# A change to a kernel

A Trainium2 kernel in Tile. Each change is traced through the code before it is run; then its result is given, and at the end why.

## The reference

~~~python
import numpy as np
import jax
import jax.numpy as jnp
def _softmax(x, axis=-1):
    return jax.nn.softmax(x, axis=axis)
def _gelu(x):
    return jax.nn.gelu(x, approximate=True)
def _silu(x):
    return jax.nn.silu(x)
def _sigmoid(x):
    return jax.nn.sigmoid(x)
def _layernorm(x, axis=-1, eps=1e-05):
    m = jnp.mean(x, axis=axis, keepdims=True)
    v = jnp.var(x, axis=axis, keepdims=True)
    return (x - m) / jnp.sqrt(v + eps)
def _scatter_add(tgt, idx, src, axis=0):
    return tgt.at[idx].add(src)
def _segment_sum(src, seg, n):
    return jax.ops.segment_sum(src, seg, n)
kernel_name = 'mk_sandwich_d1_jaxref_r8_e0248d'
def setup_inputs(seed: int=0):
    np.random.seed(seed)
    _w = jnp.asarray
    def _L0_attn_setup():
        import jax, jax.numpy as jnp
        import numpy as np
        B, T, C = (4, 512, 128)
        key = jax.random.key(seed)
        ks = jax.random.split(key, 6)
        s = 1.0 / np.sqrt(C)
        x = jax.random.normal(ks[0], (B, T, C), dtype=jnp.float32)
        Wi = jax.random.uniform(ks[1], (C, C), jnp.float32, -s, s)
        bi = jax.random.uniform(ks[2], (C,), jnp.float32, -s, s)
        Wr = jax.random.uniform(ks[3], (C, C), jnp.float32, -s, s)
        br = jax.random.uniform(ks[4], (C,), jnp.float32, -s, s)
        cap_lambda = jax.random.uniform(ks[5], (1,), jnp.float32, 0.9, 0.999)
        return {'x': x, 'Wi': Wi, 'bi': bi, 'Wr': Wr, 'br': br, 'cap_lambda': cap_lambda}
    _L0_attn_in = _L0_attn_setup()
    def _L0_ffn_setup():
        import jax, jax.numpy as jnp
        import numpy as np
        E = 32
        K = 4
        H = 128
        I = 96
        ROUTED_SCALING_FACTOR = 1.0
        key = jax.random.key(seed)
        k0, k1, k2, k3, k4, k5 = jax.random.split(key, 6)
        return {'hidden_states': jax.random.normal(k0, (1, 256, H), jnp.float32), 'gate_w': jax.random.normal(k1, (E, H), jnp.float32) * 0.02, 'w1': jax.random.normal(k2, (E, H, I), jnp.float32) * 0.02, 'w3': jax.random.normal(k3, (E, H, I), jnp.float32) * 0.02, 'w2': jax.random.normal(k4, (E, I, H), jnp.float32) * 0.02, 'e_bias': jax.random.normal(k5, (E,), jnp.float32) * 0.02}
    _L0_ffn_in = _L0_ffn_setup()
    _d = {'L0_attn_x': _L0_attn_in['x'], 'L0_attn_Wi': _L0_attn_in['Wi'], 'L0_attn_bi': _L0_attn_in['bi'], 'L0_attn_Wr': _L0_attn_in['Wr'], 'L0_attn_br': _L0_attn_in['br'], 'L0_attn_cap_lambda': _L0_attn_in['cap_lambda'], 'L0_ffn_gate_w': _L0_ffn_in['gate_w'], 'L0_ffn_w1': _L0_ffn_in['w1'], 'L0_ffn_w3': _L0_ffn_in['w3'], 'L0_ffn_w2': _L0_ffn_in['w2'], 'L0_ffn_e_bias': _L0_ffn_in['e_bias']}
    _x0 = _d['L0_attn_x']
    _d['L0_attn_x'] = jax.random.normal(jax.random.fold_in(jax.random.key(seed), 1), (16, 256, 128), dtype=_x0.dtype)
    del _x0
    return _d
def reference(L0_attn_x, L0_attn_Wi, L0_attn_bi, L0_attn_Wr, L0_attn_br, L0_attn_cap_lambda, L0_ffn_gate_w, L0_ffn_w1, L0_ffn_w3, L0_ffn_w2, L0_ffn_e_bias):
    def _L0_attn_ref(x, Wi, bi, Wr, br, cap_lambda):
        import jax, jax.numpy as jnp
        import numpy as np
        B, T, C = (4, 512, 128)
        it = jax.nn.sigmoid(jnp.einsum('btc,dc->btd', x, Wi) + bi)
        rt = jax.nn.sigmoid(jnp.einsum('btc,dc->btd', x, Wr) + br)
        at = jnp.exp(-8.0 * jax.nn.softplus(cap_lambda) * rt)
        gx = jnp.sqrt(1.0 - at ** 2) * (it * x)
        def step(h, inp):
            a, g = inp
            h = a * h + g
            return (h, h)
        _, ys = jax.lax.scan(step, jnp.zeros((x.shape[0], x.shape[2]), x.dtype), (jnp.swapaxes(at, 0, 1), jnp.swapaxes(gx, 0, 1)))
        return jnp.swapaxes(ys, 0, 1)
    def _L0_ffn_ref(hidden_states, gate_w, w1, w3, w2, e_bias):
        import jax, jax.numpy as jnp
        import numpy as np
        E = 32
        K = 4
        H = 128
        I = 96
        ROUTED_SCALING_FACTOR = 1.0
        orig_shape = hidden_states.shape
        x = hidden_states.reshape(-1, orig_shape[-1])
        T = x.shape[0]
        router_logits = x @ gate_w.T
        scores = jax.nn.sigmoid(router_logits.astype(jnp.float32))
        _, topk_ids = jax.lax.top_k(scores + e_bias[None, :], K)
        topk_w = jnp.take_along_axis(scores, topk_ids, axis=1)
        topk_w = topk_w / jnp.sum(topk_w, axis=1, keepdims=True)
        combine = jnp.zeros((T, E), jnp.float32).at[jnp.arange(T)[:, None], topk_ids].add(topk_w)
        g = jnp.einsum('th,ehi->tei', x, w1)
        u = jnp.einsum('th,ehi->tei', x, w3)
        a = jax.nn.silu(g) * u * combine[:, :, None].astype(x.dtype)
        out = jnp.einsum('tei,eih->th', a, w2)
        out = out * ROUTED_SCALING_FACTOR
        return out.reshape(orig_shape)
    x = L0_attn_x
    x = x + _layernorm(_L0_attn_ref(_layernorm(x, axis=-1), L0_attn_Wi, L0_attn_bi, L0_attn_Wr, L0_attn_br, L0_attn_cap_lambda), axis=-1)
    x = x + _layernorm(_L0_ffn_ref(_layernorm(x, axis=-1), L0_ffn_gate_w, L0_ffn_w1, L0_ffn_w3, L0_ffn_w2, L0_ffn_e_bias), axis=-1)
    return x
_drawn_inputs = setup_inputs
def setup_inputs(seed=0):
    import zlib
    import numpy as np
    out = dict(_drawn_inputs(seed))
    spreads = {}
    factors = {'L0_attn_br': 4.451}
    for name, (base, spread) in spreads.items():
        noise = np.random.default_rng([zlib.crc32(name.encode()), seed]).standard_normal(out[name].shape)
        drawn = base * np.exp(spread * noise) if base else spread * noise
        out[name] = jnp.asarray(drawn.astype(out[name].dtype))
    for name, factor in factors.items():
        out[name] = (out[name] * factor).astype(out[name].dtype)
    return out
~~~

## The kernel

This version passes the check below.

~~~python
from contextlib import ExitStack
import concourse.bass as bass
import concourse.tile as tile
from concourse import mybir
from concourse.masks import make_identity
from concourse._compat import with_exitstack
F32 = mybir.dt.float32
BF16 = mybir.dt.bfloat16
AF = mybir.ActivationFunctionType
ALU = mybir.AluOpType
AX = mybir.AxisListType
P = 128
EPS = 1e-5
TOPK = 4
LAG = 2
@with_exitstack
def tile_gated_scan_then_moe(
    ctx: ExitStack,
    tc: tile.TileContext,
    x: bass.AP,
    Wi: bass.AP,
    bi: bass.AP,
    Wr: bass.AP,
    br: bass.AP,
    cap_lambda: bass.AP,
    gate_w: bass.AP,
    w1: bass.AP,
    w3: bass.AP,
    w2: bass.AP,
    e_bias: bass.AP,
    out: bass.AP,
):
    nc = tc.nc
    B, T, C = x.shape
    E, H, I = w1.shape
    NB = E * I // P
    TPC = 4
    CH = TPC * P
    NCHUNK = B * T // CH
    SEQS = CH // T
    assert C == P and H == P and E * I % P == 0 and CH % T == 0 and 3 * E <= P
    x_rows = x.rearrange("b t c -> (b t) c").rearrange("(n p) c -> p n c", p=P)
    out_rows = out.rearrange("b t c -> (b t) c").rearrange("(n p) c -> p n c", p=P)
    const = ctx.enter_context(tc.tile_pool(name="const", bufs=1))
    work = ctx.enter_context(tc.tile_pool(name="work", bufs=2))
    small = ctx.enter_context(tc.tile_pool(name="small", bufs=3))
    hid = ctx.enter_context(tc.tile_pool(name="hid", bufs=4))
    ps_f = ctx.enter_context(tc.tile_pool(name="ps_f", bufs=5, space=bass.MemoryType.PSUM))
    ps_o = ctx.enter_context(tc.tile_pool(name="ps_o", bufs=1, space=bass.MemoryType.PSUM))
    ps_m = ctx.enter_context(tc.tile_pool(name="ps_m", bufs=2, space=bass.MemoryType.PSUM))
    def misc_psum(name, dtype=F32):
        return ps_m.tile([P, CH], dtype, tag="misc", name=name)
    x_all = const.tile([P, NCHUNK * TPC, C], F32, name="x_all")
    w1_sb = const.tile([P, E, I], F32, name="w1_sb")
    w3_sb = const.tile([P, E, I], F32, name="w3_sb")
    w2_sb = const.tile([P, NB, H], F32, name="w2_sb")
    wi_in = const.tile([P, C], F32, name="wi_in")
    wr_in = const.tile([P, C], F32, name="wr_in")
    gw_in = const.tile([E, H], F32, name="gw_in")
    bi_sb = const.tile([P, 1], F32, name="bi_sb")
    br_sb = const.tile([P, 1], F32, name="br_sb")
    cap = const.tile([P, 1], F32, name="cap")
    eb = const.tile([P, 1, E], F32, name="eb")
    def load_x(c):
        nc.sync.dma_start(
            out=x_all[:, c * TPC : (c + 1) * TPC, :],
            in_=x_rows[:, c * TPC : (c + 1) * TPC, :],
        )
    load_x(0)
    nc.scalar.dma_start(out=wi_in, in_=Wi)
    nc.scalar.dma_start(out=wr_in, in_=Wr)
    nc.scalar.dma_start(out=cap, in_=cap_lambda.partition_broadcast(P))
    nc.scalar.dma_start(out=bi_sb, in_=bi.rearrange("(p o) -> p o", o=1))
    nc.scalar.dma_start(out=br_sb, in_=br.rearrange("(p o) -> p o", o=1))
    nc.scalar.dma_start(out=gw_in, in_=gate_w)
    nc.scalar.dma_start(out=eb[:, 0, :], in_=e_bias.partition_broadcast(P))
    w2_rows = w2.rearrange("e i h -> (e i) h").rearrange("(k p) h -> p k h", p=P)
    PIECES = 4
    for s in range(PIECES):
        es = slice(s * E // PIECES, (s + 1) * E // PIECES)
        ks = slice(s * NB // PIECES, (s + 1) * NB // PIECES)
        nc.sync.dma_start(out=w1_sb[:, es, :], in_=w1[es].rearrange("e h i -> h e i"))
        nc.scalar.dma_start(out=w3_sb[:, es, :], in_=w3[es].rearrange("e h i -> h e i"))
        nc.sync.dma_start(out=w2_sb[:, ks, :], in_=w2_rows[:, ks, :])
    for c in range(1, NCHUNK):
        load_x(c)
    w1_f = w1_sb.rearrange("h e i -> h (e i)")
    w3_f = w3_sb.rearrange("h e i -> h (e i)")
    ident = const.tile([P, P], F32, name="ident")
    make_identity(nc, ident)
    ident_b = const.tile([P, P], BF16, name="ident_b")
    make_identity(nc, ident_b)
    eps_t = const.tile([P, 1], F32, name="eps_t")
    nc.gpsimd.memset(eps_t, EPS)
    carry = const.tile([P, TPC, E], F32, name="carry")
    nc.gpsimd.memset(carry, 1.0)
    nc.gpsimd.memset(carry[:, :, 0:1], 0.0)
    spread = const.tile([3 * E, NB * P], BF16, name="spread")
    nc.gpsimd.memset(spread[0:E, :], 1.0)
    nc.gpsimd.affine_select(
        out=spread[0:E, :], in_=spread[0:E, :], compare_op=ALU.is_ge, fill=0.0,
        base=0, pattern=[[1, NB * P]], channel_multiplier=-I,
    )
    nc.gpsimd.affine_select(
        out=spread[0:E, :], in_=spread[0:E, :], compare_op=ALU.is_ge, fill=0.0,
        base=I - 1, pattern=[[-1, NB * P]], channel_multiplier=I,
    )
    nc.gpsimd.tensor_copy(spread[E : 2 * E, :], spread[0:E, :])
    nc.gpsimd.tensor_copy(spread[2 * E : 3 * E, :], spread[0:E, :])
    wiT = const.tile([P, C], F32, name="wiT")
    wrT = const.tile([P, C], F32, name="wrT")
    gwT = const.tile([P, E], F32, name="gwT")
    for dst, src, rows in ((wiT, wi_in, P), (wrT, wr_in, P), (gwT, gw_in, E)):
        pt = misc_psum("wT_ps")
        nc.tensor.transpose(pt[:, :rows], src, ident[:rows, :rows])
        nc.scalar.copy(dst, pt[:, :rows])
    decay = const.tile([P, 1], F32, name="decay")
    nabs = const.tile([P, 1], F32, name="nabs")
    nc.vector.tensor_scalar(nabs, cap, -1.0, None, ALU.mult)
    nc.vector.tensor_tensor(nabs, nabs, cap, ALU.min)
    y = const.tile([P, 1], F32, name="y")
    nc.scalar.activation(y, nabs, AF.Exp)
    u = const.tile([P, 1], F32, name="u")
    nc.vector.tensor_scalar(u, y, 1.0, None, ALU.add)
    um1 = const.tile([P, 1], F32, name="um1")
    nc.vector.tensor_scalar(um1, u, 1.0, None, ALU.subtract)
    isz = const.tile([P, 1], F32, name="isz")
    nc.vector.tensor_scalar(isz, um1, 0.0, None, ALU.is_equal)
    lnu = const.tile([P, 1], F32, name="lnu")
    nc.scalar.activation(lnu, u, AF.Ln)
    nc.vector.tensor_tensor(lnu, lnu, isz, ALU.add)
    nc.vector.tensor_tensor(um1, um1, isz, ALU.add)
    nc.vector.reciprocal(um1, um1)
    nc.vector.tensor_tensor(y, y, um1, ALU.mult)
    nc.vector.tensor_tensor(y, y, lnu, ALU.mult)
    nc.vector.tensor_scalar(decay, cap, 0.0, None, ALU.max)
    nc.vector.tensor_tensor(decay, decay, y, ALU.add)
    nc.vector.tensor_scalar(decay, decay, -8.0, None, ALU.mult)
    def layernorm(dst, src, name):
        stats = small.tile([P, TPC, 6], F32, tag="stats", name=f"st_{name}")
        mv = small.tile([P, TPC, 2], F32, tag="mv", name=f"mv_{name}")
        for j in range(TPC):
            nc.vector.bn_stats(stats[:, j, :], src[:, j, :])
        for j in range(TPC):
            nc.vector.bn_aggr(mv[:, j, :], stats[:, j, :])
        rstd = small.tile([P, TPC], F32, tag="rstd", name=f"rs_{name}")
        nc.scalar.activation(rstd, mv[:, :, 1], AF.Sqrt, bias=eps_t)
        yield
        nc.vector.reciprocal(rstd, rstd)
        for j in range(TPC):
            nc.vector.tensor_scalar(
                dst[:, j, :], src[:, j, :], mv[:, j, 0:1], rstd[:, j : j + 1],
                ALU.subtract, ALU.mult,
            )
        yield
    def swap(dst, src, name):
        pt = misc_psum(f"sw_{name}")
        for j in range(TPC):
            nc.tensor.transpose(pt[:, j * P : (j + 1) * P], src[:, j, :], ident)
        nc.scalar.copy(dst, pt)
        yield
    def mix(c, got):
        xc = x_all[:, c * TPC : (c + 1) * TPC, :]
        xn = work.tile([P, TPC, C], F32, tag="xn", name=f"xn_{c}")
        yield from layernorm(xn, xc, f"a{c}")
        xnT = work.tile([P, CH], F32, tag="xnT", name=f"xnT_{c}")
        yield from swap(xnT, xn, f"a{c}")
        gates = []
        for wT, b_sb, n in ((wiT, bi_sb, "i"), (wrT, br_sb, "r")):
            pg = misc_psum(f"p{n}_{c}")
            nc.tensor.matmul(pg, lhsT=wT, rhs=xnT, start=True, stop=True)
            gate = work.tile([P, CH], F32, tag=f"g{n}", name=f"g{n}_{c}")
            nc.scalar.activation(gate, pg, AF.Sigmoid, bias=b_sb)
            gates.append(gate)
        it, rt = gates
        yield
        nc.gpsimd.tensor_tensor(it, it, xnT, ALU.mult)
        at = work.tile([P, CH], F32, tag="at", name=f"at_{c}")
        nc.scalar.activation(at, rt, AF.Exp, scale=decay)
        yield
        root = work.tile([P, CH], F32, tag="root", name=f"root_{c}")
        nc.vector.scalar_tensor_tensor(root, at, -1.0, at, ALU.mult, ALU.mult)
        nc.vector.tensor_scalar(root, root, 1.0, 0.0, ALU.add, ALU.max)
        nc.scalar.activation(root, root, AF.Sqrt)
        yield
        nc.gpsimd.tensor_tensor(root, root, it, ALU.mult)
        yield
        hs = work.tile([P, TPC, P], F32, tag="hs", name=f"hs_{c}")
        hs_f = hs.rearrange("d n t -> d (n t)")
        for s in range(SEQS):
            ss = slice(s * T, (s + 1) * T)
            nc.vector.tensor_tensor_scan(
                hs_f[:, ss], at[:, ss], root[:, ss], 0.0, ALU.mult, ALU.add
            )
        yield
        pt = misc_psum(f"back_{c}")
        for j in range(TPC):
            nc.tensor.transpose(pt[:, j * P : (j + 1) * P], hs[:, j, :], ident)
        x1 = work.tile([P, TPC, C], F32, tag="x1", name=f"x1_{c}", bufs=3)
        yield from layernorm(x1, pt.rearrange("p (n c) -> p n c", n=TPC), f"b{c}")
        nc.gpsimd.tensor_tensor(x1, x1, xc, ALU.add)
        yield
        hn = work.tile([P, TPC, C], F32, tag="xn", name=f"hn_{c}")
        yield from layernorm(hn, x1, f"c{c}")
        hT = work.tile([P, CH], F32, tag="hT", name=f"hT_{c}")
        yield from swap(hT, hn, f"c{c}")
        pl = misc_psum(f"pl_{c}")
        for j in range(TPC):
            nc.tensor.matmul(
                pl[:, j * E : (j + 1) * E], lhsT=hT[:, j * P : (j + 1) * P], rhs=gwT,
                start=True, stop=True,
            )
        scores = small.tile([P, TPC, E], F32, tag="scores", name=f"sc_{c}")
        nc.scalar.activation(scores.rearrange("p n e -> p (n e)"), pl[:, : TPC * E], AF.Sigmoid)
        yield
        sel = small.tile([P, TPC, E], F32, tag="sel", name=f"sel_{c}")
        nc.vector.tensor_tensor(sel, scores, eb.to_broadcast([P, TPC, E]), ALU.add)
        top = small.tile([P, TPC, 8], F32, tag="top", name=f"top_{c}")
        for j in range(TPC):
            nc.vector.max(top[:, j, :], sel[:, j, :])
        least = top[:, :, TOPK - 1 : TOPK].to_broadcast([P, TPC, E])
        chosen = small.tile([P, TPC, E], F32, tag="chosen", name=f"ch_{c}")
        nc.vector.tensor_tensor(chosen, sel, least, ALU.is_gt)
        tied = small.tile([P, TPC, E], F32, tag="tied", name=f"tied_{c}")
        nc.vector.tensor_tensor(tied, sel, least, ALU.is_equal)
        room = small.tile([P, TPC, 1], F32, tag="room", name=f"room_{c}")
        nc.vector.tensor_reduce(room[:, :, 0], chosen, AX.X, ALU.add)
        nc.vector.tensor_scalar(room, room, -1.0, float(TOPK), ALU.mult, ALU.add)
        rank = small.tile([P, TPC, E], F32, tag="rank", name=f"rank_{c}")
        nc.vector.tensor_tensor_scan(
            rank.rearrange("p n e -> p (n e)"), carry.rearrange("p n e -> p (n e)"),
            tied.rearrange("p n e -> p (n e)"), 0.0, ALU.mult, ALU.add,
        )
        nc.vector.tensor_tensor(rank, rank, room.to_broadcast([P, TPC, E]), ALU.is_le)
        nc.vector.tensor_tensor(tied, tied, rank, ALU.mult)
        nc.vector.tensor_tensor(chosen, chosen, tied, ALU.add)
        yield
        comb = small.tile([P, TPC, E], F32, tag="comb", name=f"comb_{c}")
        nc.vector.tensor_tensor(comb, chosen, scores, ALU.mult)
        total = small.tile([P, TPC, 1], F32, tag="total", name=f"tot_{c}")
        nc.vector.tensor_reduce(total[:, :, 0], comb, AX.X, ALU.add)
        nc.vector.reciprocal(total, total)
        nc.vector.tensor_tensor(comb, comb, total.to_broadcast([P, TPC, E]), ALU.mult)
        parts = small.tile([P, TPC, 3, E], BF16, tag="parts", name=f"parts_{c}")
        nc.vector.tensor_copy(parts[:, :, 0, :], comb)
        nc.vector.tensor_tensor(comb, comb, parts[:, :, 0, :], ALU.subtract)
        nc.vector.tensor_copy(parts[:, :, 1, :], comb)
        nc.vector.tensor_tensor(parts[:, :, 2, :], comb, parts[:, :, 1, :], ALU.subtract)
        yield
        pc = misc_psum(f"pc_{c}", BF16)
        for j in range(TPC):
            nc.tensor.transpose(
                pc[: 3 * E, j * P : (j + 1) * P],
                parts[:, j, :, :].rearrange("p s e -> p (s e)"), ident_b,
            )
        combT = work.tile([3 * E, CH], BF16, tag="combT", name=f"combT_{c}")
        nc.scalar.copy(combT, pc[: 3 * E, :])
        got[c] = (x1, hT, combT)
        yield
    def finish(c, acc, x1):
        ffT = work.tile([P, TPC, P], F32, tag="ffT", name=f"ffT_{c}")
        nc.scalar.copy(ffT.rearrange("h n t -> h (n t)"), acc)
        yield
        pt = misc_psum(f"ff_{c}")
        for j in range(TPC):
            nc.tensor.transpose(pt[:, j * P : (j + 1) * P], ffT[:, j, :], ident)
        res = work.tile([P, TPC, C], F32, tag="res", name=f"res_{c}")
        yield from layernorm(res, pt.rearrange("p (n c) -> p n c", n=TPC), f"d{c}")
        nc.gpsimd.tensor_tensor(res, res, x1, ALU.add)
        nc.sync.dma_start(out=out_rows[:, c * TPC : (c + 1) * TPC, :], in_=res)
        yield
    def experts(c, hT, combT, beside):
        acc = ps_o.tile([P, CH], F32, tag="acc", name=f"acc_{c}")
        acts = {}
        def down(k):
            nc.tensor.matmul(
                acc, lhsT=w2_sb[:, k, :], rhs=acts.pop(k), start=(k == 0), stop=(k == NB - 1)
            )
        for k in range(NB):
            ks = slice(k * P, (k + 1) * P)
            pg = ps_f.tile([P, CH], F32, tag="f", name=f"pg_{c}_{k}")
            nc.tensor.matmul(pg, lhsT=w1_f[:, ks], rhs=hT, start=True, stop=True)
            pu = ps_f.tile([P, CH], F32, tag="f", name=f"pu_{c}_{k}")
            nc.tensor.matmul(pu, lhsT=w3_f[:, ks], rhs=hT, start=True, stop=True)
            pw = ps_f.tile([P, CH], F32, tag="f", name=f"pw_{c}_{k}")
            nc.tensor.matmul(pw, lhsT=spread[:, ks], rhs=combT, start=True, stop=True)
            if k >= LAG:
                down(k - LAG)
            a = hid.tile([P, CH], F32, tag="a", name=f"a_{c}_{k}")
            nc.scalar.activation(a, pg, AF.Silu)
            nc.vector.tensor_tensor(a, a, pu, ALU.mult)
            nc.vector.tensor_tensor(a, a, pw, ALU.mult)
            acts[k] = a
            next(beside, None)
        for k in range(NB - LAG, NB):
            down(k)
        return acc
    def in_turn(*generators):
        for g in generators:
            yield from g
    ready = {}
    for _ in mix(0, ready):
        pass
    last = None
    for c in range(NCHUNK):
        x1, hT, combT = ready.pop(c)
        todo = [finish(*last)] if last else []
        if c + 1 < NCHUNK:
            todo.append(mix(c + 1, ready))
        beside = in_turn(*todo)
        acc = experts(c, hT, combT, beside)
        for _ in beside:
            pass
        last = (c, acc, x1)
    for _ in finish(*last):
        pass
_INS = [
    "L0_attn_x", "L0_attn_Wi", "L0_attn_bi", "L0_attn_Wr", "L0_attn_br", "L0_attn_cap_lambda",
    "L0_ffn_gate_w", "L0_ffn_w1", "L0_ffn_w3", "L0_ffn_w2", "L0_ffn_e_bias",
]
_OUTS = [((16, 256, 128), "float32")]
def kernel(**inputs):
    import numpy as _np
    import concourse.bacc as _bacc
    import concourse.tile as _tile
    from concourse import mybir as _mybir
    from concourse.bass_utils import run_bass_kernel_spmd as _run
    nc = _bacc.Bacc("TRN2", target_bir_lowering=False, num_devices=1)
    arrays, args = {}, []
    for name in _INS:
        a = _np.ascontiguousarray(inputs[name])
        arrays[f"in_{name}_dram"] = a
        args.append(nc.dram_tensor(f"in_{name}_dram", a.shape, _mybir.dt.from_np(a.dtype), kind="ExternalInput").ap())
    for i, (shape, dtype) in enumerate(_OUTS):
        dt = _mybir.dt.from_np(_np.dtype(dtype))
        args.append(nc.dram_tensor(f"out_{i}_dram", shape, dt, kind="ExternalOutput").ap())
    with _tile.TileContext(nc) as tc:
        tile_gated_scan_then_moe(tc, *args)
    r = _run(nc, [arrays], core_ids=[0])
    got = tuple(r.results[0][f"out_{i}_dram"] for i in range(len(_OUTS)))
    return got[0]
~~~

## The check

Each version is built for the chip and then run in the instruction-level simulator with its race detector on. The run must end, and the outputs must be finite and agree with the reference within bounds. A version can fail by a data race, a semaphore race, a deadlock, NaN or inf, wrong values, a read of memory that it has not written, or a refusal by the build. The simulator fills memory that was never written with NaN and refuses most reads of bytes that still belong to an earlier tile. Tile gives a tile its slot at its first write; tiles of one tag take their slots in the order in which the code first writes them, while other ready work may be reordered; a deadlock over slots is found when the kernel is built. The race detector takes semaphore waits and drains, with what follows from them, as order. Queue order serves between TensorE's matmuls and transposes, except in the row-tile case below; on another engine it does not order a compute instruction's write after an earlier compute instruction's read, whatever the distance. It also counts as data races, when nothing orders them, two engines on one PSUM bank and 32-partition quadrant, reads included; two matmuls from different row tiles of one tiling mode into one bank and quadrant; and two Pool instructions in which different Q7 cores both read or both write the same 16 partitions, the cores being counted from each operand's start partition. A wait on an engine's compute instruction covers its earlier compute instructions. Most reads of SBUF or PSUM bytes last written under another tensor's name are refused, padding included.

## Change 1, to the kernel above

~~~diff
--- before.py
+++ after.py
@@ -6,13 +6,17 @@
 from concourse._compat import with_exitstack
 F32 = mybir.dt.float32
 BF16 = mybir.dt.bfloat16
+I32 = mybir.dt.int32
+U32 = mybir.dt.uint32
 AF = mybir.ActivationFunctionType
 ALU = mybir.AluOpType
 AX = mybir.AxisListType
+ET = mybir.EngineType
 P = 128
 EPS = 1e-5
-TOPK = 4
-LAG = 2
+K = 4
+NGROUP = 2
+NOWHERE = 1.0e6
 @with_exitstack
 def tile_gated_scan_then_moe(
     ctx: ExitStack,
@@ -33,27 +37,40 @@
     nc = tc.nc
     B, T, C = x.shape
     E, H, I = w1.shape
-    NB = E * I // P
+    N = B * T
     TPC = 4
     CH = TPC * P
-    NCHUNK = B * T // CH
+    TG = N // NGROUP
+    NC = TG // CH
+    NT = TG // P
     SEQS = CH // T
-    assert C == P and H == P and E * I % P == 0 and CH % T == 0 and 3 * E <= P
+    NB = TG * K // P + E - 1
+    RW = H + K + 1
+    QB = 4
+    assert C == P and H == P and CH % T == 0
     x_rows = x.rearrange("b t c -> (b t) c").rearrange("(n p) c -> p n c", p=P)
     out_rows = out.rearrange("b t c -> (b t) c").rearrange("(n p) c -> p n c", p=P)
+    rows_in = [
+        nc.dram_tensor(f"rows_in_{g}", (E * TG + E * P, RW), F32, kind="Internal").ap()
+        for g in range(NGROUP)
+    ]
+    rows_out = [
+        nc.dram_tensor(f"rows_out_{g}", (K * TG, H), F32, kind="Internal").ap()
+        for g in range(NGROUP)
+    ]
     const = ctx.enter_context(tc.tile_pool(name="const", bufs=1))
     work = ctx.enter_context(tc.tile_pool(name="work", bufs=2))
     small = ctx.enter_context(tc.tile_pool(name="small", bufs=3))
-    hid = ctx.enter_context(tc.tile_pool(name="hid", bufs=4))
-    ps_f = ctx.enter_context(tc.tile_pool(name="ps_f", bufs=5, space=bass.MemoryType.PSUM))
-    ps_o = ctx.enter_context(tc.tile_pool(name="ps_o", bufs=1, space=bass.MemoryType.PSUM))
+    blk = ctx.enter_context(tc.tile_pool(name="blk", bufs=3))
     ps_m = ctx.enter_context(tc.tile_pool(name="ps_m", bufs=2, space=bass.MemoryType.PSUM))
+    ps_t = ctx.enter_context(tc.tile_pool(name="ps_t", bufs=2, space=bass.MemoryType.PSUM))
+    ps_g = ctx.enter_context(tc.tile_pool(name="ps_g", bufs=2, space=bass.MemoryType.PSUM))
+    ps_y = ctx.enter_context(tc.tile_pool(name="ps_y", bufs=2, space=bass.MemoryType.PSUM))
     def misc_psum(name, dtype=F32):
         return ps_m.tile([P, CH], dtype, tag="misc", name=name)
-    x_all = const.tile([P, NCHUNK * TPC, C], F32, name="x_all")
-    w1_sb = const.tile([P, E, I], F32, name="w1_sb")
-    w3_sb = const.tile([P, E, I], F32, name="w3_sb")
-    w2_sb = const.tile([P, NB, H], F32, name="w2_sb")
+    x_all = const.tile([P, N // P, C], F32, name="x_all")
+    w13 = const.tile([P, E + 1, 2 * I], F32, name="w13")
+    w2_sb = const.tile([I, E + 1, H], F32, name="w2_sb")
     wi_in = const.tile([P, C], F32, name="wi_in")
     wr_in = const.tile([P, C], F32, name="wr_in")
     gw_in = const.tile([E, H], F32, name="gw_in")
@@ -74,39 +91,46 @@
     nc.scalar.dma_start(out=br_sb, in_=br.rearrange("(p o) -> p o", o=1))
     nc.scalar.dma_start(out=gw_in, in_=gate_w)
     nc.scalar.dma_start(out=eb[:, 0, :], in_=e_bias.partition_broadcast(P))
-    w2_rows = w2.rearrange("e i h -> (e i) h").rearrange("(k p) h -> p k h", p=P)
+    for c in range(1, N // CH):
+        load_x(c)
     PIECES = 4
     for s in range(PIECES):
         es = slice(s * E // PIECES, (s + 1) * E // PIECES)
-        ks = slice(s * NB // PIECES, (s + 1) * NB // PIECES)
-        nc.sync.dma_start(out=w1_sb[:, es, :], in_=w1[es].rearrange("e h i -> h e i"))
-        nc.scalar.dma_start(out=w3_sb[:, es, :], in_=w3[es].rearrange("e h i -> h e i"))
-        nc.sync.dma_start(out=w2_sb[:, ks, :], in_=w2_rows[:, ks, :])
-    for c in range(1, NCHUNK):
-        load_x(c)
-    w1_f = w1_sb.rearrange("h e i -> h (e i)")
-    w3_f = w3_sb.rearrange("h e i -> h (e i)")
+        nc.sync.dma_start(out=w13[:, es, 0:I], in_=w1[es].rearrange("e h i -> h e i"))
+        nc.sync.dma_start(out=w13[:, es, I : 2 * I], in_=w3[es].rearrange("e h i -> h e i"))
+        nc.sync.dma_start(out=w2_sb[:, es, :], in_=w2[es].rearrange("e i h -> i e h"))
     ident = const.tile([P, P], F32, name="ident")
     make_identity(nc, ident)
-    ident_b = const.tile([P, P], BF16, name="ident_b")
-    make_identity(nc, ident_b)
     eps_t = const.tile([P, 1], F32, name="eps_t")
     nc.gpsimd.memset(eps_t, EPS)
-    carry = const.tile([P, TPC, E], F32, name="carry")
-    nc.gpsimd.memset(carry, 1.0)
-    nc.gpsimd.memset(carry[:, :, 0:1], 0.0)
-    spread = const.tile([3 * E, NB * P], BF16, name="spread")
-    nc.gpsimd.memset(spread[0:E, :], 1.0)
+    nc.gpsimd.memset(w13[:, E, :], 0.0)
+    nc.gpsimd.memset(w2_sb[:, E, :], 0.0)
+    ones = const.tile([P, P], BF16, name="ones")
+    nc.gpsimd.memset(ones, 1.0)
+    before = const.tile([P, P], BF16, name="before")
     nc.gpsimd.affine_select(
-        out=spread[0:E, :], in_=spread[0:E, :], compare_op=ALU.is_ge, fill=0.0,
-        base=0, pattern=[[1, NB * P]], channel_multiplier=-I,
+        out=before, in_=ones, compare_op=ALU.is_gt, fill=0.0,
+        base=0, pattern=[[1, P]], channel_multiplier=-1,
     )
-    nc.gpsimd.affine_select(
-        out=spread[0:E, :], in_=spread[0:E, :], compare_op=ALU.is_ge, fill=0.0,
-        base=I - 1, pattern=[[-1, NB * P]], channel_multiplier=I,
-    )
-    nc.gpsimd.tensor_copy(spread[E : 2 * E, :], spread[0:E, :])
-    nc.gpsimd.tensor_copy(spread[2 * E : 3 * E, :], spread[0:E, :])
+    def iota(name, parts, pattern, base=0, mult=0):
+        n = 1
+        for _, count in pattern:
+            n *= count
+        t = const.tile([parts, n], F32, name=name)
+        nc.gpsimd.iota(
+            t, pattern=pattern, base=base, channel_multiplier=mult,
+            allow_small_or_imprecise_dtypes=True,
+        )
+        return t
+    expert_of = iota("expert_of", P, [[1, E]])
+    room_of = iota("room_of", P, [[TG, E]])
+    kth = iota("kth", P, [[TG, K]])
+    token_of = iota("token_of", P, [[P, NT]], mult=1)
+    part_of = iota("part_of", P, [[0, 1]], mult=1)
+    block_of = iota("block_of", E, [[1, NB]])
+    slot_of = iota("slot_of", P, [[P, NB]], mult=1)
+    first_of = iota("first_of", E, [[P, NB]])
+    own_room = iota("own_room", E, [[0, 1]], mult=TG)
     wiT = const.tile([P, C], F32, name="wiT")
     wrT = const.tile([P, C], F32, name="wrT")
     gwT = const.tile([P, E], F32, name="gwT")
@@ -159,7 +183,21 @@
             nc.tensor.transpose(pt[:, j * P : (j + 1) * P], src[:, j, :], ident)
         nc.scalar.copy(dst, pt)
         yield
-    def mix(c, got):
+    filled = [const.tile([P, E], F32, name=f"filled_{g}") for g in range(NGROUP)]
+    share = [const.tile([P, NT, K], F32, name=f"share_{g}") for g in range(NGROUP)]
+    sent = [[] for _ in range(NGROUP)]
+    back = [[] for _ in range(NGROUP)]
+    for g in range(NGROUP):
+        nc.gpsimd.tensor_copy(filled[g], room_of)
+    def after(ins, others):
+        for o in others:
+            tc.add_manual_dep(
+                ins.ins, o.ins.name,
+                mybir.DependencyInfo(mybir.DependencyClass.Sync, mybir.DependencyReason.DATA),
+                reason="rows in DRAM",
+            )
+    def mix(g, cg):
+        c = g * NC + cg
         xc = x_all[:, c * TPC : (c + 1) * TPC, :]
         xn = work.tile([P, TPC, C], F32, tag="xn", name=f"xn_{c}")
         yield from layernorm(xn, xc, f"a{c}")
@@ -174,7 +212,7 @@
             gates.append(gate)
         it, rt = gates
         yield
-        nc.gpsimd.tensor_tensor(it, it, xnT, ALU.mult)
+        nc.vector.tensor_tensor(it, it, xnT, ALU.mult)
         at = work.tile([P, CH], F32, tag="at", name=f"at_{c}")
         nc.scalar.activation(at, rt, AF.Exp, scale=decay)
         yield
@@ -183,8 +221,7 @@
         nc.vector.tensor_scalar(root, root, 1.0, 0.0, ALU.add, ALU.max)
         nc.scalar.activation(root, root, AF.Sqrt)
         yield
-        nc.gpsimd.tensor_tensor(root, root, it, ALU.mult)
-        yield
+        nc.vector.tensor_tensor(root, root, it, ALU.mult)
         hs = work.tile([P, TPC, P], F32, tag="hs", name=f"hs_{c}")
         hs_f = hs.rearrange("d n t -> d (n t)")
         for s in range(SEQS):
@@ -196,12 +233,13 @@
         pt = misc_psum(f"back_{c}")
         for j in range(TPC):
             nc.tensor.transpose(pt[:, j * P : (j + 1) * P], hs[:, j, :], ident)
-        x1 = work.tile([P, TPC, C], F32, tag="x1", name=f"x1_{c}", bufs=3)
-        yield from layernorm(x1, pt.rearrange("p (n c) -> p n c", n=TPC), f"b{c}")
-        nc.gpsimd.tensor_tensor(x1, x1, xc, ALU.add)
-        yield
-        hn = work.tile([P, TPC, C], F32, tag="xn", name=f"hn_{c}")
-        yield from layernorm(hn, x1, f"c{c}")
+        h1 = work.tile([P, TPC, C], F32, tag="xn", name=f"h1_{c}")
+        yield from layernorm(h1, pt.rearrange("p (n c) -> p n c", n=TPC), f"b{c}")
+        nc.vector.tensor_tensor(xc, xc, h1, ALU.add)
+        yield
+        row = work.tile([P, TPC, RW], F32, tag="row", name=f"row_{c}")
+        hn = row[:, :, 0:H]
+        yield from layernorm(hn, xc, f"c{c}")
         hT = work.tile([P, CH], F32, tag="hT", name=f"hT_{c}")
         yield from swap(hT, hn, f"c{c}")
         pl = misc_psum(f"pl_{c}")
@@ -216,104 +254,242 @@
         sel = small.tile([P, TPC, E], F32, tag="sel", name=f"sel_{c}")
         nc.vector.tensor_tensor(sel, scores, eb.to_broadcast([P, TPC, E]), ALU.add)
         top = small.tile([P, TPC, 8], F32, tag="top", name=f"top_{c}")
+        which = small.tile([P, TPC, 8], U32, tag="which", name=f"which_{c}")
         for j in range(TPC):
             nc.vector.max(top[:, j, :], sel[:, j, :])
-        least = top[:, :, TOPK - 1 : TOPK].to_broadcast([P, TPC, E])
-        chosen = small.tile([P, TPC, E], F32, tag="chosen", name=f"ch_{c}")
-        nc.vector.tensor_tensor(chosen, sel, least, ALU.is_gt)
-        tied = small.tile([P, TPC, E], F32, tag="tied", name=f"tied_{c}")
-        nc.vector.tensor_tensor(tied, sel, least, ALU.is_equal)
-        room = small.tile([P, TPC, 1], F32, tag="room", name=f"room_{c}")
-        nc.vector.tensor_reduce(room[:, :, 0], chosen, AX.X, ALU.add)
-        nc.vector.tensor_scalar(room, room, -1.0, float(TOPK), ALU.mult, ALU.add)
-        rank = small.tile([P, TPC, E], F32, tag="rank", name=f"rank_{c}")
-        nc.vector.tensor_tensor_scan(
-            rank.rearrange("p n e -> p (n e)"), carry.rearrange("p n e -> p (n e)"),
-            tied.rearrange("p n e -> p (n e)"), 0.0, ALU.mult, ALU.add,
-        )
-        nc.vector.tensor_tensor(rank, rank, room.to_broadcast([P, TPC, E]), ALU.is_le)
-        nc.vector.tensor_tensor(tied, tied, rank, ALU.mult)
-        nc.vector.tensor_tensor(chosen, chosen, tied, ALU.add)
-        yield
-        comb = small.tile([P, TPC, E], F32, tag="comb", name=f"comb_{c}")
-        nc.vector.tensor_tensor(comb, chosen, scores, ALU.mult)
+        for j in range(TPC):
+            nc.vector.max_index(which[:, j, :], top[:, j, :], sel[:, j, :])
+        hot = work.tile([P, TPC, K, E], F32, tag="hot", name=f"hot_{c}")
+        nc.vector.tensor_tensor(
+            hot,
+            expert_of.unsqueeze(1).unsqueeze(1).to_broadcast([P, TPC, K, E]),
+            which[:, :, 0:K].unsqueeze(3).to_broadcast([P, TPC, K, E]),
+            ALU.is_equal,
+        )
+        chose = small.tile([P, TPC, E], BF16, tag="chose", name=f"chose_{c}")
+        with nc.allow_low_precision("counts of at most one"):
+            nc.vector.tensor_reduce(chose, hot.rearrange("p j k e -> p j e k"), AX.X, ALU.add)
+        yield
+        pr = misc_psum(f"rank_{c}")
+        rank = pr[:, : (TPC + 1) * E].rearrange("p (j e) -> p j e", e=E)
+        nc.tensor.matmul(rank[:, 0:TPC, :], lhsT=before, rhs=chose, start=True, stop=False,
+                         skip_group_check=True)
+        for j in range(TPC - 1):
+            nc.tensor.matmul(
+                rank[:, j + 1 : TPC, :], lhsT=ones,
+                rhs=chose[:, j : j + 1, :].to_broadcast([P, TPC - 1 - j, E]),
+                start=False, stop=False, skip_group_check=True,
+            )
+        for j in range(TPC):
+            nc.tensor.matmul(rank[:, TPC, :], lhsT=ones, rhs=chose[:, j, :],
+                             start=False, stop=(j == TPC - 1), skip_group_check=True)
+        place = small.tile([P, TPC, E], F32, tag="place", name=f"place_{c}")
+        nc.vector.tensor_tensor(
+            place, rank[:, 0:TPC, :], filled[g].unsqueeze(1).to_broadcast([P, TPC, E]), ALU.add
+        )
+        nc.vector.tensor_tensor(filled[g], filled[g], rank[:, TPC, :], ALU.add)
+        yield
+        prod = work.tile([P, TPC, K, E], F32, tag="prod", name=f"prod_{c}")
+        nc.vector.tensor_tensor(
+            prod, hot, place.unsqueeze(2).to_broadcast([P, TPC, K, E]), ALU.mult
+        )
+        nc.vector.tensor_reduce(row[:, :, H : H + K], prod, AX.X, ALU.add)
+        nc.vector.tensor_copy(
+            row[:, :, H + K : RW], token_of[:, cg * TPC : (cg + 1) * TPC].unsqueeze(2)
+        )
+        rows = small.tile([P, TPC, K], I32, tag="rows", name=f"rows_{c}")
+        nc.vector.tensor_copy(rows, row[:, :, H : H + K])
+        for j in range(TPC):
+            for k in range(K):
+                sent[g].append(
+                    nc.gpsimd.indirect_dma_start(
+                        out=rows_in[g],
+                        out_offset=bass.IndirectOffsetOnAxis(ap=rows[:, j, k : k + 1], axis=0),
+                        in_=row[:, j, :], in_offset=None,
+                        bounds_check=E * TG - 1, oob_is_err=False,
+                    )
+                )
+        yield
+        wk = small.tile([P, TPC, K], F32, tag="wk", name=f"wk_{c}")
+        nc.vector.tensor_tensor(
+            prod, hot, scores.unsqueeze(2).to_broadcast([P, TPC, K, E]), ALU.mult
+        )
+        nc.vector.tensor_reduce(wk, prod, AX.X, ALU.add)
         total = small.tile([P, TPC, 1], F32, tag="total", name=f"tot_{c}")
-        nc.vector.tensor_reduce(total[:, :, 0], comb, AX.X, ALU.add)
+        nc.vector.tensor_reduce(total[:, :, 0], wk, AX.X, ALU.add)
         nc.vector.reciprocal(total, total)
-        nc.vector.tensor_tensor(comb, comb, total.to_broadcast([P, TPC, E]), ALU.mult)
-        parts = small.tile([P, TPC, 3, E], BF16, tag="parts", name=f"parts_{c}")
-        nc.vector.tensor_copy(parts[:, :, 0, :], comb)
-        nc.vector.tensor_tensor(comb, comb, parts[:, :, 0, :], ALU.subtract)
-        nc.vector.tensor_copy(parts[:, :, 1, :], comb)
-        nc.vector.tensor_tensor(parts[:, :, 2, :], comb, parts[:, :, 1, :], ALU.subtract)
-        yield
-        pc = misc_psum(f"pc_{c}", BF16)
-        for j in range(TPC):
-            nc.tensor.transpose(
-                pc[: 3 * E, j * P : (j + 1) * P],
-                parts[:, j, :, :].rearrange("p s e -> p (s e)"), ident_b,
-            )
-        combT = work.tile([3 * E, CH], BF16, tag="combT", name=f"combT_{c}")
-        nc.scalar.copy(combT, pc[: 3 * E, :])
-        got[c] = (x1, hT, combT)
-        yield
-    def finish(c, acc, x1):
-        ffT = work.tile([P, TPC, P], F32, tag="ffT", name=f"ffT_{c}")
-        nc.scalar.copy(ffT.rearrange("h n t -> h (n t)"), acc)
-        yield
-        pt = misc_psum(f"ff_{c}")
-        for j in range(TPC):
-            nc.tensor.transpose(pt[:, j * P : (j + 1) * P], ffT[:, j, :], ident)
+        nc.vector.tensor_tensor(
+            share[g][:, cg * TPC : (cg + 1) * TPC, :], wk, total.to_broadcast([P, TPC, K]),
+            ALU.mult,
+        )
+        yield
+    def table(g):
+        pt = misc_psum(f"cnt_{g}")
+        nc.tensor.transpose(pt[:E, :P], filled[g], ident)
+        n = small.tile([E, 1], F32, tag="n", name=f"n_{g}")
+        nc.vector.tensor_tensor(n, pt[:E, 0:1], own_room, ALU.subtract)
+        ni = small.tile([E, 1], I32, tag="ni", name=f"ni_{g}")
+        nc.vector.tensor_scalar(ni, n, float(P - 1), None, ALU.add)
+        nc.vector.tensor_scalar(ni, ni, 7, None, ALU.arith_shift_right)
+        blocks = small.tile([E, 1], F32, tag="blocks", name=f"blocks_{g}")
+        nc.vector.tensor_copy(blocks, ni)
+        blocks_b = small.tile([E, 1], BF16, tag="blocks_b", name=f"blocks_b_{g}")
+        nc.vector.tensor_copy(blocks_b, ni)
+        pb = misc_psum(f"first_{g}")
+        nc.tensor.matmul(pb[:E, 0:1], lhsT=before[:E, :E], rhs=blocks_b, start=True, stop=True)
+        first = small.tile([E, 1], F32, tag="first", name=f"first_{g}")
+        nc.vector.tensor_copy(first, pb[:E, 0:1])
+        last = small.tile([E, 1], F32, tag="last", name=f"last_{g}")
+        nc.vector.tensor_tensor(last, first, blocks, ALU.add)
+        past = small.tile([E, 1], F32, tag="past", name=f"past_{g}")
+        nc.vector.scalar_tensor_tensor(past, first, float(P), n, ALU.mult, ALU.add)
+        parts = small.tile([E, 3, NB], BF16, tag="parts", name=f"parts_{g}", bufs=1)
+        nc.vector.tensor_scalar(parts[:, 0, :], block_of, last, None, ALU.is_ge)
+        nc.vector.tensor_scalar(parts[:, 1, :], block_of, last, blocks, ALU.is_ge, ALU.mult)
+        live = small.tile([E, NB], F32, tag="live", name=f"live_{g}", bufs=1)
+        nc.vector.tensor_scalar(live, first_of, past, -1.0, ALU.subtract, ALU.mult)
+        nc.vector.tensor_scalar(live, live, float(P), 0.0, ALU.min, ALU.max)
+        nc.vector.scalar_tensor_tensor(
+            parts[:, 2, :], block_of, first, live, ALU.is_ge, ALU.mult
+        )
+        ps = misc_psum(f"list_{g}")
+        nc.tensor.matmul(
+            ps[:, : 3 * NB], lhsT=ones[:E, :], rhs=parts.rearrange("e s i -> e (s i)"),
+            start=True, stop=True,
+        )
+        whose, skip, used = (ps[:, s * NB : (s + 1) * NB] for s in range(3))
+        own = const.tile([P, NB], F32, name=f"own_{g}")
+        nc.vector.scalar_tensor_tensor(own, whose, float(TG), slot_of, ALU.mult, ALU.add)
+        nc.vector.scalar_tensor_tensor(own, skip, -float(P), own, ALU.mult, ALU.add)
+        real = const.tile([P, NB], I32, name=f"real_{g}")
+        nc.vector.tensor_scalar(real, used, part_of, None, ALU.is_gt)
+        where = const.tile([P, NB], I32, name=f"where_{g}")
+        nc.vector.tensor_copy(where[0:1, :], own[0:1, :])
+        expert = const.tile([P, NB], I32, name=f"expert_{g}")
+        nc.vector.tensor_copy(expert[0:1, :], whose[0:1, :])
+        return own, real, where, expert
+    def experts(g, own, real, where, expert):
+        for q in range(0, NB, QB):
+            nb = min(QB, NB - q)
+            n_ = f"{g}_{q}"
+            xb = blk.tile([P, QB, RW], F32, tag="xb", name=f"xb_{n_}", bufs=4)
+            for b in range(nb):
+                r = nc.values_load(
+                    where[0:1, q + b : q + b + 1], engines={ET.SP},
+                    min_val=0, max_val=E * TG + E * P - P,
+                    skip_runtime_bounds_check_because="a block starts within the table",
+                )
+                ld = nc.sync.dma_start(out=xb[:, b, :], in_=rows_in[g][bass.ds(r, P), :])
+                after(ld, sent[g])
+            hit = small.tile([P, QB, K], F32, tag="hit", name=f"hit_{n_}")
+            nc.vector.tensor_tensor(
+                hit[:, :nb, :], xb[:, :nb, H : H + K],
+                own[:, q : q + nb].unsqueeze(2).to_broadcast([P, nb, K]), ALU.is_equal,
+            )
+            nc.vector.tensor_tensor(
+                hit[:, :nb, :], hit[:, :nb, :],
+                kth.unsqueeze(1).to_broadcast([P, nb, K]), ALU.mult,
+            )
+            dest = small.tile([P, QB], F32, tag="dest", name=f"dest_{n_}")
+            nc.vector.tensor_reduce(dest[:, :nb], hit[:, :nb, :], AX.X, ALU.add)
+            nc.vector.tensor_tensor(dest[:, :nb], dest[:, :nb], xb[:, :nb, RW - 1], ALU.add)
+            goal = small.tile([P, QB], F32, tag="goal", name=f"goal_{n_}")
+            nc.gpsimd.memset(goal, NOWHERE)
+            nc.vector.copy_predicated(goal[:, :nb], real[:, q : q + nb], dest[:, :nb])
+            goal_i = small.tile([P, QB], I32, tag="goal_i", name=f"goal_i_{n_}", bufs=4)
+            nc.vector.tensor_copy(goal_i[:, :nb], goal[:, :nb])
+            pt = ps_t.tile([P, QB * P], F32, tag="t", name=f"xT_ps_{n_}")
+            for b in range(nb):
+                nc.tensor.transpose(pt[:, b * P : (b + 1) * P], xb[:, b, 0:H], ident)
+            xT = blk.tile([P, QB * P], F32, tag="xT", name=f"xT_{n_}")
+            nc.scalar.copy(xT[:, : nb * P], pt[:, : nb * P])
+            act = blk.tile([P, QB, I], F32, tag="act", name=f"act_{n_}")
+            es = []
+            for h in range(0, nb, 2):
+                m = min(2, nb - h)
+                pg = ps_g.tile([P, 2, 2 * I], F32, tag="g", name=f"gu_{n_}_{h}")
+                for b in range(m):
+                    e = nc.values_load(
+                        expert[0:1, q + h + b : q + h + b + 1], engines={ET.PE},
+                        min_val=0, max_val=E,
+                        skip_runtime_bounds_check_because="an expert's number, or E",
+                    )
+                    es.append(e)
+                    nc.tensor.matmul(
+                        pg[:, b, :], lhsT=xT[:, (h + b) * P : (h + b + 1) * P],
+                        rhs=w13[:, bass.ds(e, 1), :].rearrange("h o i -> h (o i)"),
+                        start=True, stop=True,
+                    )
+                nc.scalar.activation(act[:, h : h + m, :], pg[:, :m, 0:I], AF.Silu)
+                nc.vector.tensor_tensor(
+                    act[:, h : h + m, :], act[:, h : h + m, :], pg[:, :m, I : 2 * I], ALU.mult
+                )
+            pa = ps_t.tile([P, QB * P], F32, tag="t", name=f"aT_ps_{n_}")
+            for b in range(nb):
+                nc.tensor.transpose(pa[:I, b * P : (b + 1) * P], act[:, b, :], ident)
+            aT = blk.tile([I, QB * P], F32, tag="aT", name=f"aT_{n_}")
+            nc.scalar.copy(aT[:, : nb * P], pa[:I, : nb * P])
+            py = ps_y.tile([P, QB, H], F32, tag="y", name=f"y_ps_{n_}")
+            for b in range(nb):
+                nc.tensor.matmul(
+                    py[:, b, :], lhsT=aT[:, b * P : (b + 1) * P],
+                    rhs=w2_sb[:, bass.ds(es[b], 1), :].rearrange("i o h -> i (o h)"),
+                    start=True, stop=True,
+                )
+            yb = blk.tile([P, QB, H], F32, tag="yb", name=f"yb_{n_}", bufs=4)
+            nc.vector.tensor_copy(yb[:, :nb, :], py[:, :nb, :])
+            for b in range(nb):
+                back[g].append(
+                    nc.gpsimd.indirect_dma_start(
+                        out=rows_out[g],
+                        out_offset=bass.IndirectOffsetOnAxis(ap=goal_i[:, b : b + 1], axis=0),
+                        in_=yb[:, b, :], in_offset=None,
+                        bounds_check=K * TG - 1, oob_is_err=False,
+                    )
+                )
+            yield
+    def combine(g, cg):
+        c = g * NC + cg
+        xc = x_all[:, c * TPC : (c + 1) * TPC, :]
+        yk = work.tile([P, TPC, K, H], F32, tag="yk", name=f"yk_{c}")
+        view = rows_out[g].rearrange("(k n p) h -> p k n h", k=K, p=P)
+        for k in range(K):
+            eng = nc.sync if k % 2 else nc.scalar
+            ld = eng.dma_start(out=yk[:, :, k, :], in_=view[:, k, cg * TPC : (cg + 1) * TPC, :])
+            after(ld, back[g])
+        yield
+        ff = work.tile([P, TPC, H], F32, tag="ff", name=f"ff_{c}")
+        for j in range(TPC):
+            w = share[g][:, cg * TPC + j, :]
+            nc.vector.tensor_scalar(ff[:, j, :], yk[:, j, 0, :], w[:, 0:1], None, ALU.mult)
+            for k in range(1, K):
+                nc.vector.scalar_tensor_tensor(
+                    ff[:, j, :], yk[:, j, k, :], w[:, k : k + 1], ff[:, j, :],
+                    ALU.mult, ALU.add,
+                )
+        yield
         res = work.tile([P, TPC, C], F32, tag="res", name=f"res_{c}")
-        yield from layernorm(res, pt.rearrange("p (n c) -> p n c", n=TPC), f"d{c}")
-        nc.gpsimd.tensor_tensor(res, res, x1, ALU.add)
+        yield from layernorm(res, ff, f"d{c}")
+        nc.gpsimd.tensor_tensor(res, res, xc, ALU.add)
         nc.sync.dma_start(out=out_rows[:, c * TPC : (c + 1) * TPC, :], in_=res)
         yield
-    def experts(c, hT, combT, beside):
-        acc = ps_o.tile([P, CH], F32, tag="acc", name=f"acc_{c}")
-        acts = {}
-        def down(k):
-            nc.tensor.matmul(
-                acc, lhsT=w2_sb[:, k, :], rhs=acts.pop(k), start=(k == 0), stop=(k == NB - 1)
-            )
-        for k in range(NB):
-            ks = slice(k * P, (k + 1) * P)
-            pg = ps_f.tile([P, CH], F32, tag="f", name=f"pg_{c}_{k}")
-            nc.tensor.matmul(pg, lhsT=w1_f[:, ks], rhs=hT, start=True, stop=True)
-            pu = ps_f.tile([P, CH], F32, tag="f", name=f"pu_{c}_{k}")
-            nc.tensor.matmul(pu, lhsT=w3_f[:, ks], rhs=hT, start=True, stop=True)
-            pw = ps_f.tile([P, CH], F32, tag="f", name=f"pw_{c}_{k}")
-            nc.tensor.matmul(pw, lhsT=spread[:, ks], rhs=combT, start=True, stop=True)
-            if k >= LAG:
-                down(k - LAG)
-            a = hid.tile([P, CH], F32, tag="a", name=f"a_{c}_{k}")
-            nc.scalar.activation(a, pg, AF.Silu)
-            nc.vector.tensor_tensor(a, a, pu, ALU.mult)
-            nc.vector.tensor_tensor(a, a, pw, ALU.mult)
-            acts[k] = a
-            next(beside, None)
-        for k in range(NB - LAG, NB):
-            down(k)
-        return acc
     def in_turn(*generators):
         for g in generators:
             yield from g
-    ready = {}
-    for _ in mix(0, ready):
-        pass
-    last = None
-    for c in range(NCHUNK):
-        x1, hT, combT = ready.pop(c)
-        todo = [finish(*last)] if last else []
-        if c + 1 < NCHUNK:
-            todo.append(mix(c + 1, ready))
-        beside = in_turn(*todo)
-        acc = experts(c, hT, combT, beside)
+    def run(main, beside=iter(()), each=1):
+        for _ in main:
+            for _ in range(each):
+                next(beside, None)
         for _ in beside:
             pass
-        last = (c, acc, x1)
-    for _ in finish(*last):
-        pass
+    run(in_turn(*(mix(0, cg) for cg in range(NC))))
+    for g in range(NGROUP):
+        blocks = table(g)
+        todo = [combine(g - 1, cg) for cg in range(NC)] if g else []
+        if g + 1 < NGROUP:
+            todo += [mix(g + 1, cg) for cg in range(NC)]
+        run(experts(g, *blocks), in_turn(*todo), each=3)
+    run(in_turn(*(combine(NGROUP - 1, cg) for cg in range(NC))))
 _INS = [
     "L0_attn_x", "L0_attn_Wi", "L0_attn_bi", "L0_attn_Wr", "L0_attn_br", "L0_attn_cap_lambda",
     "L0_ffn_gate_w", "L0_ffn_w1", "L0_ffn_w3", "L0_ffn_w2", "L0_ffn_e_bias",
~~~

### Trace

1. Hunks in order.
- Constants: `K`, `NGROUP = 2`, `NOWHERE` replace `TOPK` and `LAG`.
- Sizes: `TG = 2048`, `NC = 4`, `NT = 16`, `NB = 64 + 31 = 95`, `RW = 133`, `QB = 4`. DRAM `rows_in` is [69632, 133] and `rows_out` [8192, 128], per group. PSUM pools are `ps_m`, `ps_t`, `ps_g`, `ps_y`.
- Weights: `w13` [128, 33, 192] and `w2_sb` [96, 33, 128], slot 32 zeroed; `ones`, `before` and iotas replace `spread` and `carry`.
- `filled`, `share`, `sent`, `back`, `after` are new.
- `mix` updates `xc` in place, builds `row`, ranks tokens and scatters rows.
- `table`, the new `experts`, `combine` and `run` replace the dense loop.

2. Space. PSUM: four pools of 2 one-bank tiles make 8 banks. `pg` is 2·192·4 = 1536 B, `py` 2048 B, `pt` 2048 B. SBUF: weights and `x_all` are 25344 + 16896 + 16384, about 59 KB, other constants under 10 KB; `work` is about 34.9 KB × 2; `blk` about 34 KB; `small` about 10 KB. About 185 KB lies well below 208 KB.

3. Selection. `nc.vector.max_index` gives `which`; `hot` compares `expert_of` with it and is one-hot per k. The U32 input is converted and small. Broadcast patterns such as `place.unsqueeze(2)` need three free dims. `chose` is 0 or 1, exact in BF16.

4. Does `rank` accumulate rightly in one bank? The first matmul has `start=True` over columns 0–127 and clears the bank's bits. For j=0 the `ones` matmul adds to tiles 1–3, j=2 to tile 3. Columns 128–159 have clear bits, so the first `start=False` write there overwrites and the next three add. This is the overwrite-if-clear rule of the Trainium skill's PSUM page. No second `start=True` interrupts the group.

5. Places. `before[p, m]` is 1 where m − p > 0, so `rank` counts earlier tokens; `filled` begins at e·2048. The `place` line reads `filled[g]` before its update, and Tile tracks that. Both instructions take one PSUM input. Places are unique and lie below 65536, exact in F32 and within `bounds_check=E * TG - 1`.

6. `row` completeness: layernorm writes 0–127, the reduce 128–131, `token_of` 132. All 133 columns exist before the scatter. A group issues 4·4·4 = 64 scatters onto disjoint rows, so no pair writes the same bytes.

7. `table`. `ni` is (n + 127) >> 7, at most 16, integer input and output for the shift. `first` sums earlier blocks, `last = first + blocks`, `past = 128·first + n`. `parts` holds values up to 128, exact in BF16; the list matmul has 285 columns, within one bank. For a block of expert e, `whose` counts experts with last ≤ i, thus e, empty ones included; `skip` is first[e]. `own` is e·2048 + 128·(i − first) + p. Correct.

8. Trailing blocks: `whose` = 32, start 65536 + 128·(i − total). Total is at least 64, so the largest excess is 30·128, below the slack of 4096 rows. `values_load` maximum 69504 plus 128 equals 69632, in bounds. Expert index 32 selects the zeroed slot.

9. Order on DRAM. `after(ld, sent[g])` ties each load to all 64 scatters with a Sync edge, and `combine` is tied to all of `back[g]`. When `experts(g)` is built, every `mix(g, ·)` has been drained by `run`; likewise `back[g-1]` is full before `combine(g - 1)`. The Trainium skill says completion semaphores are the ordering between DMAs, which these edges request. How the detector bounds an indirect write is not printed.

10. Does a block load rows that no scatter wrote? Yes: an expert with n not a multiple of 128 leaves a tail, and trailing blocks are wholly unwritten. DRAM holds NaN there, so `xb` carries NaN rows. The question is where NaN travels.

11. In the index path: `is_equal` on NaN gives 0; `dest` adds the token column and becomes NaN in unreal rows. `goal` starts at 1e6 everywhere by memset, and `copy_predicated` takes `dest` only where `real` holds, i.e. p < used. So `goal_i` is finite, and unreal rows exceed `bounds_check=K * TG - 1` with `oob_is_err=False`, hence are dropped.

12. In the data path: `nc.tensor.transpose` uses the PE's transpose mode; if it were an ordinary product with the identity, 0·NaN would spoil every token of a partial block. The skill's statement that transposes write the input dtype uncast points to data movement. Then `lhsT=xT` puts tokens on output partitions, so a NaN token spoils its own row only; the act transpose and down matmul keep the same property. `yb` NaN rows are dropped by step 11. NaN stays in the padding, unless a check objects to NaN in an intermediate or to reading unwritten DRAM.

13. `experts` trips. q=0: nb=4, h=0 and 2. q=92: nb=3, h=2 has m=1; all reads use `:nb` or `:m`, so the unwritten part of `xb`, `act` and `pt` is not touched. `goal` is memset whole. Two `start=True` matmuls share a `pg` bank at disjoint columns; neither accumulates, so cleared bits cost nothing. `where` and `expert` are written on partition 0 only and read there only.

14. `combine`. Each (token, k) has exactly one slot with `real`, and `hit` matches the place, giving k·2048 + token; `rows_out` is thus written in full. `view` splits (k n p) consistently with `token_of` = n·128 + p. `share` is the matching weight.

15. Schedule: `run(experts, ..., each=3)` makes 24·3 = 72 steps, then drains the rest. `ps_m` is used by `mix` in order, each tile read before its successor but one; `xn` and `h1` alternate in two slots. Pool operands start at partition 0. Dynamic weight slices are read-only after load.

16. Weighing: indices, bounds, slots and PSUM groups all close. The riskiest access is the load of unwritten `rows_in` rows; `copy_predicated` with `oob_is_err=False` keeps it out of the output. The remaining doubt is a check on NaN or unwritten DRAM met on the way, along with the treatment of indirect writes. A pass is forecast, with NaN as the likeliest failure.

Verdict before the run: it passes the check (chance of passing: 66 in 100).

### Result

The version produced NaN or inf.

~~~text
NonfiniteError: rows_in_0 has 16492 nan elements, 96.875%
~~~

## Trying a fix

Steps 10 and 12 foresaw this: 16492 is 96.875% of 17024 = 128·133, one block load from `rows_in_0`, with 4 rows written and 124 not. Masking after the load is too late; every row needs a finite value before the scatters, in both groups.

~~~diff
--- before.py
+++ after.py
@@ -104,4 +104,14 @@
     eps_t = const.tile([P, 1], F32, name="eps_t")
     nc.gpsimd.memset(eps_t, EPS)
+    STEP = 17 * RW
+    SPAN = (E * TG + E * P) // P * RW
+    assert SPAN % STEP == 0
+    empty = const.tile([P, STEP], F32, name="empty")
+    nc.gpsimd.memset(empty, 0.0)
+    blank = [[] for _ in range(NGROUP)]
+    for g in range(NGROUP):
+        flat = rows_in[g].rearrange("(p n) r -> p (n r)", p=P)
+        for s in range(0, SPAN, STEP):
+            blank[g].append(nc.sync.dma_start(out=flat[:, s : s + STEP], in_=empty))
     nc.gpsimd.memset(w13[:, E, :], 0.0)
     nc.gpsimd.memset(w2_sb[:, E, :], 0.0)
@@ -310,4 +320,5 @@
                     )
                 )
+                after(sent[g][-1], blank[g])
         yield
         wk = small.tile([P, TPC, K], F32, tag="wk", name=f"wk_{c}")
~~~

Each partition clears 544 rows in 32 DMAs of 17 rows, covering all 69632 rows, and every scatter waits for its group's clears; loads follow through the scatters. Unreal rows become zero and are still dropped. `empty` adds 9044 bytes to about 185 KB, below 208 KB. The risks are the many waits on each scatter and a race among indirect writes that the NaN refusal hid. A pass is more likely than not. Chance of passing: 70 in 100.

The patched version passed the check.

The run confirms that cleared rows end the refusal and that no second fault follows in the simulator; the patched version was not run on a chip. It is a cure, since the padding holds real zeros. "every row needs a finite value before the scatters" is false: only rows that a block load takes need a writer, and before that load. The price is 64 clearing DMAs, and each scatter must wait for its group's clears, which would otherwise be unordered with it on the rows it writes. `rows_out` needs none.

## Why change 1 failed

The rule comes from the check's text: unwritten memory is NaN, and a version can fail by reading it. An order edge does not make a writer: `after(ld, sent[g])` puts the load after the scatters, but gives a tail row no value. Before the change there was no scratch table in DRAM; the dense loop sent every token through every expert.

On a chip (not run) the padding rows are masked by `copy_predicated` and dropped by `bounds_check`. Harm there depends on whether the transpose carries NaN bits without spreading them.

The trace in hindsight. Step 10 reached the cause. The error lies in what followed: steps 11 and 12 mainly asked whether NaN reaches the output, and step 16 let `copy_predicated` with `oob_is_err=False` close the access. Step 12 did except a check on NaN or unwritten DRAM, and step 16 kept it as a doubt, yet a pass was forecast. The check left no such doubt: its printed text lists NaN and a read of memory never written as failures in themselves.

The source of the load is where the message stops, before `hit`, `goal` or the transpose matter. A partial block is enough: `ni` rounds n up to whole blocks of 128, and nothing in the failing version writes a row of `rows_in` except the scatters.

Step 12 also leaned on "uncast" as a sign that a transpose moves data without arithmetic. The Trainium skill's page on TensorE calls it a MATMUL with `transpose_mode` on, so the conclusion that NaN stays in the padding was weaker than stated. In the patched version the padding is zero, and the question no longer arises.

To carry over. When a change gathers rows into fixed blocks of a DRAM scratch table, check that every row of every block loaded, tails and idle blocks included, has a writer before the load. Masking the padding later does not excuse the read under this check.
